# A change to a kernel

A Trainium2 kernel in raw Bass. Each change is traced through the code before it is run; then its result is given, and at the end why.

## The inputs

From the reference program:

~~~python
kernel_name = 'mk_gnn_resnorm_d2_gnn_r8_118ed0'
~~~

The reference program's inputs, by name, type and shape:

~~~text
x: float32 [6250, 256]
src: int32 [106250]
dst: int32 [106250]
edge_weight: float32 [106250]
edge_weight_n2: float32 [106250]
L0_gnn_gamma: float32 [256]
L0_gnn_beta: float32 [256]
L0_gnn_W_in: float32 [256, 256]
L0_gnn_b_in: float32 [256]
L0_gnn_W_out: float32 [256, 256]
L0_gnn_b_out: float32 [256]
L0_gnn_W_x2i: float32 [512, 512]
L0_gnn_b_x2i: float32 [512]
L0_gnn_W_h2h: float32 [256, 512]
L1_gnn_weight: float32 [256, 256]
L1_gnn_bias: float32 [256]
~~~

## The kernel

This version passes the check below. Parts that the changes do not touch are left out, as marked.

~~~python
import concourse.bass as bass
import concourse.mybir as mybir
from contextlib import ExitStack
P = 128
N, D, E = 6250, 256, 106250
NT = -(-N // P)
NTP = NT + 1
FULL = N // P
TAIL = N - FULL * P
CPG = 4
GE = CPG * P
NG = -(-(E // GE + NT) // 8) * 8
NG_PLAIN = -(-(-(-E // GE)) // 8) * 8
NC = NG * CPG
NM = NG_PLAIN * CPG
NX = NC - NM
UR = 256
NU = E // UR + NT
RW = 4
SUMS = 258
MW = 260
MROWS = NG * GE
SPAN = 6
SPANS = FULL // SPAN
FIRST = 18
# ... lines 26 to 31 stand in the diff
GATHERED = NG_PLAIN
FREED = GATHERED - LAST_ROWS
UNIT_BITS = 9
FIRST_END = E // GE
EPS = 1e-5
F32 = mybir.dt.float32
BF16 = mybir.dt.bfloat16
I32 = mybir.dt.int32
ALU = mybir.AluOpType
ACT = mybir.ActivationFunctionType
AX = mybir.AxisListType
class Chain:
    def __init__(self, engine, semaphore, base=0):
        self.engine, self.semaphore, self.base, self.n = engine, semaphore, base, 0
    def __call__(self, instruction):
        instruction.then_inc(self.semaphore, 1)
        self.n += 1
        self.engine.wait_ge(self.semaphore, self.base + self.n)
def need(engine, semaphore, value):
    if not isinstance(value, int) or value > 0:
        engine.wait_ge(semaphore, value)
def is_tile(t):
    return not isinstance(t, int) or 0 <= t < NT
def over_tiles(engine, step, after=0, lag=1, turn=2):
    peeled = -(-lag // turn)
    for t in range(turn * peeled):
        step(t, t % turn)
    with engine.Fori(peeled, FULL // turn) as i:
        for s in range(turn):
            step(turn * i + s, s)
    for t in range(FULL, FULL + 1 + after):
        step(t, t % turn)
def gnn_program(nc, x, src, dst, edge_weight, edge_weight_n2, gamma, beta, w_in, b_in, w_out, b_out,
                w_x2i, b_x2i, w_h2h, w_l1, b_l1, out):
    ctx = ExitStack()
    with ctx:
# ... lines 68 to 75 left out
        S = Semaphores()
        const_rows = dram("const_rows", [2, 2 * D])
        x1_table = dram("x1_table", [NT * P, D])
        group_row = dram("group_row", [NG], I32)
# ... lines 80 to 89 left out
        def area(at, shape, dt=F32):
            n = 1
            for d in shape:
                n *= d
            v = work[:, at:at + n]
            if len(shape) == 2:
                v = v.rearrange("p (a b) -> p a b", b=shape[1])
            elif len(shape) == 3:
                v = v.rearrange("p (a b c) -> p a b c", b=shape[1], c=shape[2])
            return v if dt == F32 else v.bitcast(dt)
# ... lines 100 to 103 left out
        mask_i, scan_i = mask.bitcast(I32), scan.bitcast(I32)
# ... lines 105 to 113 left out
        slot, src_id = slot_f.bitcast(I32), src_f.bitcast(I32)
        raw_si, raw_di = area(0, [NC], I32), area(NC, [NC], I32)
        raw_place = slot_f
        raw = [area(2 * NC, [NC]), half_unit, area(X_AT - 2 * NC, [NC]), area(X_AT - NC, [NC])]
# ... lines 118 to 122 left out
        back_id = wh[:, :, :].rearrange("p k n -> p (k n)").bitcast(I32)[:, 0:2 * NU]
# ... lines 124 to 143 left out
        aligi = aligi.bitcast(I32)
        free_row = tile_tabs[0:1, 0:FREED].bitcast(I32)
# ... lines 146 to 149 left out
        part_wins = sb("part_wins", [1, PARTS // 4], I32)
        two_dests = sb("two_dests", [1, NU // 2], I32)
        dlow, dhigh = sb("dlow", [P, 2]), sb("dhigh", [P, 2])
        dlowi, dwini = sb("dlowi", [P, 2], I32), sb("dwini", [P, 2], I32)
        wide, widest = sb("wide", [P, 2]), sb("widest", [P, 1])
        flag = sb("flag", [1, 1], I32)
        low_tab = sb("low_tab", [1, NG], I32)
        low_two = sb("low_two", [1, NG // 2], I32)
        four_wins = sb("four_wins", [1, NU // 4], I32)
        wins_f = part_c(11)[0:1, 0:NU // 4]
        parts_f = part_c(11)[0:1, 2 * P:2 * P + PARTS // 4]
        pair_row = sb("pair_row", [1, NU // 2], I32)
        zeros = sb("zeros", [P, 1, MW])
        stage = sb("stage", [P, RING, CPG], I32)
        bn6, mv, rstd = sb("bn6", [P, 2, 6]), sb("mv", [P, 4, 2]), sb("rstd", [P, 4, 1])
        mv_all, rstd_all = kept[:, 0:2 * NT].rearrange("p (t k) -> p t k", k=2), kept[:, 2 * NT:3 * NT]
        big = area(0, [RING, CPG, MW])
        hot_at = RING * CPG * MW
        hot = area(hot_at, [2, CPG, P])
        hot_b = [area(hot_at + 1024 + k * GE, [CPG, P]) for k in range(2)] + [v.rearrange("p (a b) -> p a b", b=P) for v in (bio_b, bx_b)]
        hot_w = area(hot_at + 1024, [2, CPG, P])
        weighed = area(hot_at + 5440, [2, P])
        hot_ahead = area(hot_at + 4928, [GE])
        tab = area(hot_at + 2048, [RING, D])
        extra = hot_at + 3584
        cx, cg, ct = (area(extra + a, [n]) for a, n in ((0, D), (D, 3 * D), (4 * D, D)))
        pair = area(hot_at + 2048, [RING, 4, MW])
        gates_in = columns[:, 8 * D:8 * D + GATES * 4 * D].rearrange("p (k n) -> p k n", k=GATES)
        ub, gb = area(2048, [2, 2 * D]), area(3072, [2, 2 * D])
        st = area(hot_at, [2, 4, P])
        node_rows = area(hot_at + 2048, [2, D])
        result = wx[:, :, :].rearrange("p k (u d) -> p (k u) d", d=D)
        xn, hn = area(hot_at + 1024, [2, D]), area(hot_at + 1536, [2, D])
        shifted = area(hot_at + 1024, [2, 2 * D])
        mean_t = area(hot_at + 2048, [2, P])
        turned = area(hot_at + 1024, [4, 2, P])
        last_hot = [hot[:, k, :, :] for k in range(2)] + [area(hot_at + 2304 + k * GE, [CPG, P]) for k in range(LAST_HOTS - 2)]
# ... lines 187 to 192 stand in the diff
        shift_t, bio_t, w_t = area(X_AT + 2048, [2, P]), area(X_AT + 2304, [4, P]), area(X_AT + 2880, [8, P])
        const_row = xs[0:1, 2:4, :]
        in_sums = node_a[:, :, :].rearrange("p t d -> p (t d)").rearrange("p (k n) -> p k n", k=2)
        low_tiles = NTP // 2
        in_w_row = flat_c[0:1, low_tiles * MW:low_tiles * MW + NTP * P]
        in_w = sb("in_w", [P, NT])
        weight_tiles = upper[0:NT, :]
        neg_mean = in_w
        const_b = area(0, [2, 2 * D])
        def hot_flat(h):
            return hot[:, h, :, :].rearrange("p a b -> p (a b)")
        def halves(v):
            return v.rearrange("p (k n) -> p k n", k=2)
        def bank(name, n=1):
            return ctx.enter_context(nc.psum_tensor(name, [P, n * 2 * D], F32))
        banks23, banks67 = bank("ps23", 2), bank("ps67", 2)
        ps = [bank("ps0"), bank("ps1")] + [banks23[:, k * 2 * D:(k + 1) * 2 * D] for k in range(2)] + [bank("ps4"), bank("ps5")]
        ps += [banks67[:, k * 2 * D:(k + 1) * 2 * D] for k in range(2)]
        unit, picked = banks23[:, 0:NM], banks67[:, 0:NM]
        numbers_in, numbers_out = banks67[:, NM:NM + P], ps[6][:, D + P:2 * D]
        def tile_of(table, t, d=D):
            return table[:, bass.ds(t, 1), 0:d].rearrange("p o d -> p (o d)")
        def row_view(v):
            return v.rearrange("(o n) -> o n", o=1)
        edges = ((src, raw_si, "ends_loaded"), (dst, raw_di, "ends_loaded"),
                 (edge_weight, raw[2], "weight_loaded"), (edge_weight_n2, raw[3], "weight_loaded"))
        PLAIN, ALL = NG_PLAIN // RING, NG // RING
        PAIRS = NU // 2
        def pairs_of(g):
            done = [(n * PAIRS + RING * (PLAIN - FIRST) - 1) // (RING * (PLAIN - FIRST)) for n in (g - RING * FIRST, g + 1 - RING * FIRST)]
            return list(range(max(done[0], 0), min(done[1], PAIRS)))
        PACKED = NTP // 2
        LOW_BITS, WIN_BITS = 13, 6
        RANKED = 14
        RANKS_T = 3
# ... lines 228 to 238 left out
        XPAIRS = FULL // 2
        X_SHIFT = 1 + XPAIRS // RING
# ... lines 241 to 251 left out
        def batch(b):
            return range(b * RING, min((b + 1) * RING, NT))
        message_units = messages.rearrange("(n p j) c -> n p (j c)", p=P, j=UR // P)
        def units_of(engine, q):
            v = engine.value_load(pair_row[0:1, bass.ds(q, 1)]).with_bounds(min_val=0, max_val=(NU - NT) * (1 + (1 << UNIT_BITS)))
            return [(v & ((1 << UNIT_BITS) - 1)).with_bounds(min_val=0, max_val=NU - NT),
                    (v >> UNIT_BITS).with_bounds(min_val=0, max_val=NU - NT)]
        def scales_of(g):
            return [b for b in range(BATCHES) if batch(b)[-1] in finals_of(g - 1, FINAL_LAG)]
        block = ctx.enter_context(nc.Block())
        @block.sync
        def _(sp):
            sp.wait_ge(S["pads_set"], 1)
            full2 = (E - P * GE) // GE
            even = full2 // 16 * 16
            for a, to, loaded in edges:
                v = to.rearrange("p (h q) -> p h q", h=2)
                rows = a[0:(P + full2) * GE].rearrange("(g q) -> g q", q=GE)
                sp.dma_start(v[:, 0, :], rows[0:P, :]).then_inc(S[loaded], 16)
                sp.dma_start(v[0:even, 1, :], rows[P:P + even, :]).then_inc(S[loaded], 16)
            sp.wait_ge(S["flagged"], 1)
            general = nc.sync.value_load(flag[0:1, 0:1], min_val=0, max_val=1)
            with sp.If(general):
                sp.wait_ge(S["re_empty"], 1)
                for g in range(NG // 16):
                    sp.dma_start(records[g * 16 * GE:(g + 1) * 16 * GE, :].rearrange("(p q) k -> p (q k)", p=P),
                                 rec[:, 0:16 * GE // P, :].rearrange("p q k -> p (q k)")).then_inc(S["re_cleared"], 16)
                sp.wait_ge(S["re_put"], 16 * NC)
                rv = records.rearrange("(h g q) k -> h g (q k)", h=2, q=GE)
                for hh in range(2):
                    sp.dma_start(reload[:, hh, :, :].rearrange("p q k -> p (q k)"), rv[hh]).then_inc(S["re_loaded"], 16)
            sp.wait_ge(S["lows"], 1)
            sp.dma_start(group_row.rearrange("(h g) -> g h", h=2), dlowi[:, :],
                         allow_slow_non_contiguous=True).then_inc(S["low_tabs"], 16)
            sp.wait_ge(S["low_tabs"], 16)
            sp.dma_start(low_tab[:, :], row_view(group_row)).then_inc(S["low_tabs"], 16)
# ... lines 288 to 294 stand in the diff
                x_load(q, q % RING)
            for q in range(XPAIRS):
                need(sp, S["x_used"], XPAIRS - RING + q + 1 if q < RING else 0)
                need(sp, S["x_sq_used"], q - RING + 1)
                x_load(q, q % RING)
            sp.wait_ge(S["const_made"], 1)
            sp.dma_start(const_rows.rearrange("(o k) n -> o (k n)", o=1), const_row.rearrange("p k n -> p (k n)")).then_inc(S["const_moved"], 16)
            sp.wait_ge(S["const_moved"], 16)
            def out_loads(g, s):
                need(sp, S["out_mm"], g - RING + 1)
                r = nc.sync.value_load(low_tab[0:1, bass.ds(g, 1)]).with_bounds(min_val=0, max_val=N - P)
                sp.dma_start(tab[:, s, :], x[bass.ds(r, P), :]).then_inc(S[f"out_load{s}"], 16)
            def out_turn(i, first=False):
                for s in range(RING):
                    out_loads(RING * i + s, s)
                    if first and s == 1:
                        sp.wait_ge(S["prep_mm"], 4)
                        sp.dma_start(cx, x[0:P, :]).then_inc(S["cx_loaded"], 16)
                        sp.wait_ge(S["slots_ready"], 1)
                        sp.dma_start(in_w_row.rearrange("p (k d) -> p k d", d=D),
                                     zeros[0:1, :, 0:D].broadcast_to([1, NTP * P // D, D])).then_inc(S["row_cleared"], 16)
                    if s == (3 if first else 2) and is_tile(i):
                        sp.wait_ge(S["c_h"], i + 1)
                        sp.wait_ge(S["c_turned"], i + 1)
                        if isinstance(i, int) and i + 1 == FULL:
                            sp.dma_start(cx[0:TAIL, :], x[FULL * P:N, :]).then_inc(S["cx_loaded"], 16)
                        elif is_tile(i + 1):
                            sp.dma_start(cx, x[bass.ds((i + 1) * P, P), :]).then_inc(S["cx_loaded"], 16)
                    if s == 3 and is_tile(i):
                        sp.wait_ge(S["c_sum"], i + 1)
                        sp.dma_start(gate_rows[bass.ds(i * P, P), :], cg).then_inc(S["c_stored"], 16)
            out_turn(0, first=True)
            for i in range(1, FULL - 1):
                out_turn(i)
            for i in range(FULL - 1, PLAIN):
                out_turn(i)
# ... lines 331 to 338 left out
            with sp.If(general):
                for k in range(RING):
                    sp.wait_ge(S[f"sent{k}"], 16 * CPG * ALL)
            def back_load(q, k):
                need(sp, S["back_mm"], 2 * (q - RING + 1))
                need(sp, S["back_kept"], 2 * (q - RING + 1))
                units = units_of(nc.sync, q)
                for u in range(2):
                    sp.dma_start(pair[:, k, 2 * u:2 * u + 2, :].rearrange("p j c -> p (j c)"),
                                 message_units[bass.ds(units[u], 1), :, :].rearrange("o p c -> p (o c)")).then_inc(S[f"back_load{k}"], 16)
            for k in range(RING):
                back_load(k, k)
            sp.wait_ge(S["row_kept"], 16)
            sp.dma_start(weight_tiles, weight_row.rearrange("(t p) -> t p", p=P)).then_inc(S["row_back"], 16)
            for i in range(1, PAIRS // RING):
                for k in range(RING):
                    back_load(RING * i + k, k)
            def gates_load(t, s):
                need(sp, S["gate_sums"], t - GATES + 1)
                need(sp, S["xn_made"], t - GATES + 1)
                sp.dma_start(gates_in[:, s, 0:3 * D], gate_rows[bass.ds(t * P, P), :]).then_inc(S[f"gates_load{s}"], 16)
                if isinstance(t, int) and t == FULL:
                    sp.dma_start(gates_in[0:TAIL, s, 3 * D:4 * D], x[FULL * P:N, :]).then_inc(S[f"gates_load{s}"], 16)
                else:
                    sp.dma_start(gates_in[:, s, 3 * D:4 * D], x[bass.ds(t * P, P), :]).then_inc(S[f"gates_load{s}"], 16)
            sp.wait_ge(S["w_turned"], 1)
            sp.dma_start(w1[:, :, :], w_l1.rearrange("(k p) n -> p k n", p=P)).then_inc(S["weights"], 16)
            sp.dma_start(b1_b[:, :], row_view(b_l1).broadcast_to([P, D])).then_inc(S["weights"], 16)
            sp.wait_ge(S["c_stored"], 16 * NT)
            sp.wait_ge(S["sums_done"], 1)
            sp.dma_start(const_b.rearrange("p k n -> p (k n)"),
                         const_rows.rearrange("(o k) n -> o (k n)", o=1).broadcast_to([P, 4 * D])).then_inc(S["const_moved"], 16)
            def x1_store(k, n=SPAN):
                sp.wait_ge(S["rows_made"], k * SPAN + n)
                sp.dma_start(x1_table[bass.ds(k * (SPAN * P), n * P), :].rearrange("(t p) d -> p t d", p=P),
# ... lines 374 to 379 stand in the diff
                    if s == SPAN - 1:
                        x1_store(i - 3)
            gates_load(FULL, 0)
            for k in range(SPANS - 3, SPANS - 1):
                x1_store(k)
            x1_store(SPANS - 1, SPAN - 2)
            sp.wait_ge(S["rows_made"], NT)
# ... lines 387 to 399 stand in the diff
            sp.wait_ge(S["result_stored0"], 16 * (BATCHES // 2 + 2))
            sp.wait_ge(S["result_stored1"], 16 * (BATCHES // 2))
        @block.gpsimd
        def _(pool):
            link = Chain(pool, S["constants"])
            nc.gpsimd.memset(ones[:, :], 1.0)
            link(nc.gpsimd.memset(ident[:, :], 0.0))
            link(nc.gpsimd.affine_select(out=ident[:, :], in_=ident[:, :], compare_op=ALU.not_equal, fill=1.0,
                                         base=0, pattern=[[-1, P]], channel_multiplier=1))
            link(nc.gpsimd.affine_select(out=upper[:, :], in_=ones[:, :], compare_op=ALU.is_gt, fill=0.0,
                                         base=0, pattern=[[1, P]], channel_multiplier=-1))
            nc.gpsimd.memset(zeros[:, :, :], 0.0)
            nc.gpsimd.memset(eps_c[:, :], EPS)
            nc.gpsimd.iota(iota[:, :], [[1, P]], base=0, channel_multiplier=0, allow_small_or_imprecise_dtypes=True)
            nc.gpsimd.iota(iota_u, [[UR, NU]], base=0, channel_multiplier=0, allow_small_or_imprecise_dtypes=True)
            nc.gpsimd.iota(pcol[:, :], [[0, 1]], base=0, channel_multiplier=1, allow_small_or_imprecise_dtypes=True)
            nc.gpsimd.iota(iota_w[:, :], [[1, NTP]], base=0, channel_multiplier=0,
                           allow_small_or_imprecise_dtypes=True).then_inc(S["constants"], 2)
            pool.wait_ge(S["flagged"], 1)
            general = nc.gpsimd.value_load(flag[0:1, 0:1], min_val=0, max_val=1)
            with pool.If(general):
                pool.wait_ge(S["re_cleared"], 16 * (NG // 16))
                with pool.Fori(0, NC // RING) as i:
                    pool.wait_ge(S["re_staged"], i + 1)
                    pool.sem_inc(S["may"], 1)
                    for j in range(RING):
                        nc.gpsimd.indirect_dma_start(
                            out=records, out_offset=bass.IndirectOffsetOnAxis(ap=stage[:, j, 0:1], axis=0),
                            in_=rec_put[:, j, :], in_offset=None, bounds_check=NG * GE - 1, oob_is_err=False).then_inc(S["re_put"], 16)
            def gather(s, ids):
                for j in range(CPG):
                    nc.gpsimd.indirect_dma_start(
                        out=big[:, s, j, 0:D], out_offset=None, in_=x,
                        in_offset=bass.IndirectOffsetOnAxis(ap=ids[:, j:j + 1], axis=0)).then_inc(S[f"in_rows{s}"], 16)
            def scatter(s, ids):
                for j in range(CPG):
                    nc.gpsimd.indirect_dma_start(
                        out=messages, out_offset=bass.IndirectOffsetOnAxis(ap=ids[:, j:j + 1], axis=0),
                        in_=big[:, s, j, :], in_offset=None).then_inc(S[f"sent{s}"], 16)
# ... lines 439 to 453 left out
                        pool.sem_inc(S["may"], 1)
                        scatter(s, stage[:, s, :])
                for k in range(RING):
                    pool.wait_ge(S[f"sent{k}"], 16 * CPG * ALL)
            for g in range(RING * FIRST, NG_PLAIN):
                if g < RING * (FIRST + 1):
                    pool.wait_ge(S[f"sent{g % RING}"], 16 * CPG * PLAIN)
                else:
                    pool.wait_ge(S["in_mm"], g - RING + 1)
                gather(g % RING, of_group(src_id, g))
            with pool.If(general):
                with pool.Fori(PLAIN, ALL) as i:
                    for s in range(RING):
                        pool.wait_ge(S["in_staged"], RING * (i - PLAIN) + s + 1)
                        pool.sem_inc(S["may"], 1)
                        gather(s, stage[:, s, :])
            def x_and_new(t, s):
                pool.wait_ge(S["gates_made"], t + 1)
                need(pool, S["e_y"], t - 1)
                pool.sem_inc(S["may"], 1)
                new = gb[:, s % 2, D:2 * D]
                nc.gpsimd.tensor_tensor(hn[:, s % 2, :], gates_in[:, s % GATES, 2 * D:3 * D], new, ALU.subtract).then_inc(S["hn_made"], 1)
                nc.gpsimd.tensor_tensor(xn[:, s % 2, :], new, gates_in[:, s % GATES, 3 * D:4 * D], ALU.add).then_inc(S["xn_made"], 1)
                y = tile_of(node_c, t)
                pool.wait_ge(S["hn_made"], t + 1)
                nc.gpsimd.tensor_tensor(y, hn[:, s % 2, :], gb[:, s % 2, 0:D], ALU.mult).then_inc(S["e_m"], 1)
                pool.wait_ge(S["xn_made"], t + 1)
                pool.wait_ge(S["e_m"], t + 1)
                pool.sem_inc(S["may"], 1)
                nc.gpsimd.tensor_tensor(y, y, xn[:, s % 2, :], ALU.add).then_inc(S["e_y"], 1)
            over_tiles(pool, x_and_new, turn=SPAN)
            pool.wait_ge(S["x1_stored"], 16 * (SPANS + 1))
            pool.sem_inc(S["may"], 1)
            pool.wait_ge(S["back_kept"], 2 * PAIRS)
            pool.sem_inc(S["may"], 1)
            for g in range(GATHERED):
                k = g % LAST_ROWS
                if g >= LAST_ROWS:
# ... lines 492 to 499 stand in the diff
            rest = E - (P + full2) * GE
            act.wait_ge(S["pads_set"], 1)
            even = full2 // 16 * 16
            for a, to, loaded in edges:
                v = to.rearrange("p (h q) -> p h q", h=2)
                act.dma_start(v[even:full2, 1, :],
                              a[(P + even) * GE:(P + full2) * GE].rearrange("(g q) -> g q", q=GE)).then_inc(S[loaded], 16)
                act.dma_start(v[full2:full2 + 1, 1, 0:rest],
                              a[(P + full2) * GE:E].rearrange("(g q) -> g q", g=1)).then_inc(S[loaded], 16)
            act.wait_ge(S["constants"], 5)
            nc.scalar.activation(node_a[:, CLEARED:NTP, :], zeros[:, :, 0:D].broadcast_to([P, NTP - CLEARED, D]),
                                 ACT.Copy).then_inc(S["sums_cleared"], 1)
            act.wait_ge(S["weight_loaded"], 16 * 8)
            for d, s in ((wio[:, :, 0:D], w_in.rearrange("(k p) n -> p k n", p=P)),
                         (wio[:, :, D:2 * D], w_out.rearrange("(k p) n -> p k n", p=P)),
                         (wx[:, :, :], w_x2i.rearrange("(k p) n -> p k n", p=P)),
                         (wh[:, :, :], w_h2h.rearrange("(k p) n -> p k n", p=P)),
                         (gamma_b[:, :], row_view(gamma).broadcast_to([P, D])),
                         (beta_b[:, :], row_view(beta).broadcast_to([P, D])),
                         (bio_b[:, 0:D], row_view(b_in).broadcast_to([P, D])),
                         (bio_b[:, D:2 * D], row_view(b_out).broadcast_to([P, D])),
                         (bx_b, row_view(b_x2i).broadcast_to([P, 2 * D]))):
                act.dma_start(d, s).then_inc(S["weights"], 16)
            act.wait_ge(S["flagged"], 1)
            general = nc.scalar.value_load(flag[0:1, 0:1], min_val=0, max_val=1)
            def x_square(q, s, p=P, n=2):
                act.wait_ge(S["x_shifted"], q + 1)
                act.sem_inc(S["may"], 1)
                nc.scalar.activation(xs[0:p, s, 0:n * D], xs[0:p, s, 0:n * D], ACT.Square).then_inc(S["x_sq"], 1)
            def in_scale(i, s):
                act.wait_ge(S[f"in_rows{s}"], (i + 1) * 16 * CPG)
                for j in range(CPG):
                    last = nc.scalar.activation(big[:, s, j, 0:D], big[:, s, j, 0:D], ACT.Copy,
                                                scale=carried[:, bass.ds((RING * i + s) * CPG + j, 1), 1])
                last.then_inc(S["in_scaled"], 1)
# ... lines 535 to 547 left out
            for i in range(1, X_SHIFT):
                scale_turn(i)
            for i in range(X_SHIFT, X_SHIFT + XPAIRS // RING):
                for s in range(RING):
                    in_scale(i, s)
                    x_square(RING * (i - X_SHIFT) + s, s)
            x_square(XPAIRS, 0, TAIL, 1)
            scale_turn(X_SHIFT + XPAIRS // RING)
# ... lines 556 to 566 left out
            def constants():
                act.wait_ge(S["prep_mm"], 3)
                act.wait_ge(S["x_sq_used"], XPAIRS + 1)
# ... lines 570 to 608 left out
            def keep(q, k):
                v = nc.scalar.value_load(two_dests[0:1, bass.ds(q, 1)]).with_bounds(min_val=0, max_val=(CPG // 2 * PARTS - 1) * (1 + (1 << UNIT_BITS)))
                to = [(v & ((1 << UNIT_BITS) - 1)).with_bounds(min_val=0, max_val=CPG // 2 * PARTS - 1),
                      (v >> UNIT_BITS).with_bounds(min_val=0, max_val=CPG // 2 * PARTS - 1)]
                units = units_of(nc.scalar, q)
                act.wait_ge(S["back_rel"], q + 1)
                for u in range(2):
                    need(act, S["back_kept"], 2 * q + u)
                    nc.scalar.activation(back_ids[:, bass.ds(units[u], 1), :].rearrange("p o j -> p (o j)"),
                                         pair[:, k, 2 * u:2 * u + 2, D + 3], ACT.Copy)
                    nc.scalar.activation(back_units[:, bass.ds(to[u], 1), :, :].rearrange("p o j k -> p (o j) k"),
                                         pair[:, k, 2 * u:2 * u + 2, D + 1:D + 3], ACT.Copy).then_inc(S["back_kept"], 1)
            back_units = back.rearrange("p (n j) k -> p n j k", j=2)
            back_ids = back_id.rearrange("p (n j) -> p n j", j=2)
# ... lines 623 to 634 left out
            act.wait_ge(S["back_kept"], 2 * PAIRS)
# ... lines 636 to 640 left out
                    act.sem_inc(S["may"], 1)
# ... lines 642 to 656 left out
                act.sem_inc(S["may"], 1)
# ... lines 658 to 661 left out
            with act.Fori(2, SPANS) as i:
# ... lines 663 to 666 left out
            for t in range(FULL, FULL + 4):
                gates_step(t, t % 2)
                if t == FULL + 1:
                    deviation(SPANS - 2)
            nc.scalar.activation(rstd[:, 0, :], eps_c[:, :], ACT.Sqrt)
            deviation(SPANS - 1, SPAN + 1)
# ... lines 673 to 720 left out
        def _(pe):
# ... lines 722 to 729 left out
            general = nc.tensor.value_load(flag[0:1, 0:1], min_val=0, max_val=1)
# ... lines 731 to 736 left out
                        pe.wait_ge(S["re_copied"], n)
                    for j in range(CPG):
                        last = nc.tensor.transpose(ps[6][:, j * P:(j + 1) * P], by_chunk(raw[n // 2])[:, n % 2, j, :], ident[:, :])
                    last.then_inc(S["re_turned"], 1)
                place_sums(S["re_counted"], S["re_sums"])
                pe.wait_ge(S["re_copied"], 9)
                for j in range(CPG):
                    last = nc.tensor.transpose(ps[6][:, j * P:(j + 1) * P], by_chunk(raw[0])[:, 1, j, :], ident[:, :])
                last.then_inc(S["re_turned"], 1)
            pe.wait_ge(S["edges_final"], 1)
            def turn(to, v, half, turned):
                for j in range(CPG):
                    last = nc.tensor.transpose(to[:, j * P:(j + 1) * P], by_chunk(v)[:, half, j, :], ident[:, :])
                last.then_inc(turned, 1)
            for n in range(2):
                turn(ps[6 + n], raw[0], n, S["columns_turned"])
            for n in range(4):
                need(pe, S["weights_copied"], n - 1)
                turn(ps[4 + n % 2], raw[2 + n // 2], n % 2, S["weights_turned"])
            pe.wait_ge(S["lows"], 1)
            for n in range(2, 6):
                pe.wait_ge(S["columns_copied"], n - 1)
                turn(ps[6 + n % 2], (raw_place, raw[1])[n // 2 - 1], n % 2, S["columns_turned"])
            def in_mm(i, s):
                g, h = RING * i + s, s % 2
                pe.wait_ge(S["in_scaled"], g + 1)
                pe.wait_ge(S["in_hot"], g + 1)
                need(pe, S["in_added"], g - 1)
                for k in range(2):
                    for j in range(CPG):
                        last = nc.tensor.matmul(ps[4 + h][:, k * P:(k + 1) * P], big[:, s, j, k * P:(k + 1) * P],
                                                hot[:, h, j, :], start=j == 0, stop=j == CPG - 1)
                last.then_inc(S["in_mm"], 1)
            def in_turn(i, after=None):
                for s in range(RING):
                    in_mm(i, s)
# ... lines 773 to 779 stand in the diff
                nc.tensor.matmul(ps[1][:, :], ones[:, :], xs[:, (s - 2) % RING, :], start=isinstance(i, int) and i == X_SHIFT and s == 2,
                                 stop=False).then_inc(S["x_sq_used"], 1)
            def first_square_sums(i, s):
                if s >= 2:
                    x_square_sum(i, s)
            def last_square_sums(i, s):
                if s < 2:
                    x_square_sum(i, s)
                elif s == 2:
                    pe.wait_ge(S["x_sq"], XPAIRS + 1)
                    nc.tensor.matmul(ps[1][:, 0:D], ones[0:TAIL, :], xs[0:TAIL, 0, 0:D], start=False, stop=True).then_inc(S["x_sq_used"], 1)
            in_turn(0)
            in_turn(1, x_sum)
            for i in range(2, 1 + XPAIRS // RING):
                in_turn(i, x_sum)
            pe.wait_ge(S["xt_loaded"], 16)
            nc.tensor.matmul(ps[0][:, 0:D], ones[0:TAIL, :], xt[0:TAIL, :], start=False, stop=True).then_inc(S["x_sum"], 1)
            in_turn(X_SHIFT, first_square_sums)
            def tile_sums():
                pe.wait_ge(S["counted"], 2)
                nc.tensor.matmul(ps[6][0:1, 0:NU], ones[0:NT, 0:1], mask[0:NT, 0:NU], start=True, stop=True)
                nc.tensor.matmul(ps[2][0:1, 0:FREED], ones[0:NT, 0:1], mask[0:NT, NU:NU + FREED], start=True, stop=True)
                nc.tensor.matmul(ps[3][0:1, 0:PARTS], ones[0:NT, 0:1], scan[0:NT, 0:PARTS], start=True, stop=True).then_inc(S["place_sums"], 1)
            for i in range(X_SHIFT + 1, RANKED - 1):
                in_turn(i, x_square_sum)
                if i == APART:
                    place_sums(S["counted"], S["place_sums"])
                if i == APART + 1:
                    tile_sums()
            in_turn(RANKED - 1, last_square_sums)
            def turn_affine():
                pe.wait_ge(S["x_var"], 3)
                for k in range(2):
                    nc.tensor.transpose(ps[0][:, k * P:(k + 1) * P], scale_b[:, k * P:(k + 1) * P], ident[:, :])
                for k in range(2):
                    last = nc.tensor.transpose(ps[0][:, (2 + k) * P:(3 + k) * P], mean_b[:, k * P:(k + 1) * P], ident[:, :])
# ... lines 816 to 919 left out
            def back_mm(q, k):
                pe.wait_ge(S["back_hot"], q + 1)
                for u in range(2):
# ... lines 923 to 926 left out
                    last.then_inc(S["back_mm"], 1)
            for q in pairs_of(RING * FIRST):
                back_mm(q, q % RING)
            in_mm(FIRST, 0)
            for g in range(RING * FIRST + 1, NG_PLAIN):
                if g == WEIGHTS_AT:
                    pe.wait_ge(S["row_back"], 16)
# ... lines 934 to 936 left out
                for q in pairs_of(g):
                    back_mm(q, q % RING)
# ... lines 939 to 968 left out
            def second_turn(i, after=None):
                for s in range(RING):
# ... lines 971 to 973 left out
                    rows = nc.tensor.value_load(slot_row[0:1, g:g + 1], min_val=1, max_val=GATHERED)
                    k = (rows & (LAST_ROWS - 1)).with_bounds(min_val=0, max_val=LAST_ROWS - 1)
                    pe.wait_ge(S["second_landed"], rows)
                    for j in range(CPG):
                        last = nc.tensor.matmul(ps[g % LAST_SUMS][:, 0:D], last_hot[h][:, j, :],
                                                last_rows[:, bass.ds(k, 1), j * D:(j + 1) * D].rearrange("p o d -> p (o d)"),
# ... lines 980 to 1037 left out
        def _(dve):
# ... lines 1039 to 1067 left out
            general = V.value_load(flag[0:1, 0:1], min_val=0, max_val=1)
# ... lines 1069 to 1160 left out
            def stage_in(g, s):
                V.tensor_copy(stage[:, s, :], src_id[:, bass.ds(g * CPG, CPG)]).then_inc(S["in_staged"], 1)
            dve.sem_inc(S["edges_final"], 1)
            def copy_columns(n, to):
                hh = n % 2
                dve.wait_ge(S["columns_turned"], n + 1)
                V.tensor_copy(to[:, hh * NC // 2:(hh + 1) * NC // 2].rearrange("p (g j) -> p g j", j=CPG),
                              ps[6 + hh][:, :].rearrange("p (j g) -> p g j", j=CPG)).then_inc(S["columns_copied"], 1)
            for n in range(2):
                copy_columns(n, win_b)
            dve.wait_ge(S["columns_copied"], 2)
            link(V.tensor_scalar(src_id, win_b, float(N - 1), None, ALU.min))
            dve.sem_inc(S["sources_made"], 1)
            low_high()
            link(V.tensor_scalar(dlow[:, :], dlow[:, :], float(N - P), None, ALU.min))
            link(V.tensor_copy(dlowi[:, :], dlow[:, :]))
            for hh in range(2):
                c = slice(hh * GE, (hh + 1) * GE)
                last = V.tensor_scalar(raw_place[:, c], raw[1][:, c], dlow[:, hh:hh + 1], None, ALU.subtract)
            link(last)
            dve.sem_inc(S["lows"], 1)
            for n in range(2, 6):
                copy_columns(n, (place, carried[:, :, 3])[n // 2 - 1])
            dve.wait_ge(S["columns_copied"], 6)
            link(V.tensor_copy(mask_i, win_b))
            link(V.tensor_scalar(mask_im, mask_im, 7, None, ALU.logical_shift_right))
            V.tensor_copy(win_m, mask_im)
            link(V.tensor_copy(carried[:, :, 2], win_b))
            V.memset(rank_m, 0.0)
            link(V.tensor_scalar(upper_m, win_m, float(PACKED), None, ALU.is_ge))
            link(V.scalar_tensor_tensor(half_win_m, upper_m, -float(PACKED), win_m, ALU.mult, ALU.add))
            V.tensor_copy(numbers_in, iota[:, :])
            link(V.tensor_scalar(unit, upper_m, 4095.0, 1.0, ALU.mult, ALU.add))
            def x_mean():
                dve.wait_ge(S["x_sum"], 1)
                mean_of(mean_b, ps[0])
# ... lines 1197 to 1203 stand in the diff
                return run
            def x_shift_last():
                dve.wait_ge(S["x_sq_used"], XPAIRS - RING + 1)
                V.tensor_tensor(xs[0:TAIL, 0, 0:D], xt[0:TAIL, :], mean_b[0:TAIL, :], ALU.subtract).then_inc(S["x_shifted"], 1)
            def x_variance():
                dve.wait_ge(S["x_sq_used"], XPAIRS + 1)
                mean_of(scale_b, ps[1])
                dve.sem_inc(S["x_var"], 1)
            def x_affine():
                dve.wait_ge(S["x_var"], 2)
                link(V.reciprocal(scale_b[:, :], scale_b[:, :]))
                dve.wait_ge(S["weights"], LOADS_W)
                link(V.tensor_tensor(scale_b[:, :], scale_b[:, :], gamma_b[:, :], ALU.mult))
                link(V.tensor_tensor(mean_b[:, :], mean_b[:, :], scale_b[:, :], ALU.mult))
                link(V.tensor_tensor(mean_b[:, :], beta_b[:, :], mean_b[:, :], ALU.subtract))
                dve.sem_inc(S["x_var"], 1)
            def keep_affine():
                dve.wait_ge(S["affine_turned"], 1)
                V.tensor_copy(dev[:, :], ps[0][:, 0:D].rearrange("p (k n) -> p k n", k=2)[:, :, 0])
                link(V.tensor_copy(shift_t, halves(ps[0][:, D:2 * D])))
                dve.sem_inc(S["affine_kept"], 1)
            def add_biases():
                dve.wait_ge(S["prep_mm"], 1)
                V.tensor_tensor(bio_b, bio_b, ps[1][:, :], ALU.add)
                V.tensor_tensor(bx_b, bx_b, ps[2][:, :], ALU.add)
                for k in range(2):
                    last = V.tensor_scalar(wh[:, k, :], wh[:, k, :], dev[:, k:k + 1], None, ALU.mult)
                link(last)
                dve.sem_inc(S["biases"], 1)
            def scale_product(c):
                dve.wait_ge(S["prep_mm"], 3 + c)
                for k in range(2):
                    last = V.tensor_scalar(wx[:, 2 * c + k, :], ps[1 + 2 * k][:, :], dev[:, k:k + 1], None, ALU.mult)
                link(last)
                dve.sem_inc(S["w_scaled"], 1)
            def hot_in(g, s, numbers):
# ... lines 1240 to 1243 left out
            def two_lows(i, s):
                v = V.value_load(low_two[0:1, bass.ds(2 * i + s // 2, 1)]).with_bounds(min_val=0, max_val=((N - P) << LOW_BITS) + N - P)
                return [(v & ((1 << LOW_BITS) - 1)).with_bounds(min_val=0, max_val=N - P),
                        (v >> LOW_BITS).with_bounds(min_val=0, max_val=N - P)]
# ... lines 1248 to 1315 left out
            for i in range(1, X_SHIFT):
                in_turn(i, in_order(rank_steps(3 * i - 3) + rank_steps(3 * i - 2) + rank_steps(3 * i - 1)))
            x_mean()
            RANKS_X = 3 * (X_SHIFT - 1)
# ... lines 1320 to 1395 left out
            assert sum(BASES_IN.values()) == PACKED and BASED + 4 == FIRST - 2 and APART > X_SHIFT
# ... lines 1397 to 1409 left out
            for i in range(X_SHIFT, RANKED - 1):
# ... lines 1411 to 1509 left out
            with dve.If(general):
                sub = Chain(dve, S["re_base"], 2 * NTP)
                code, free = (bio_b[:, k * NX:(k + 1) * NX].bitcast(I32) for k in range(2))
# ... lines 1513 to 1542 left out
            def hot_back(q, k):
                dve.wait_ge(S["back_rel"], q + 1)
                need(dve, S["back_mm"], 2 * (q - RING + 1))
                V.tensor_tensor(hot_b[k], iota_ps[:, :].rearrange("p (o n) -> p o n", o=1).broadcast_to([P, CPG, P]),
                                pair[:, k, :, D + 2:D + 3].broadcast_to([P, CPG, P]), ALU.is_equal).then_inc(S["back_hot"], 1)
            def windows(n, of, table=four_wins):
                v = V.value_load(table[0:1, bass.ds(n, 1)]).with_bounds(min_val=0, max_val=1 << (4 * WIN_BITS))
                return [((v >> (WIN_BITS * u)) & ((1 << WIN_BITS) - 1)).with_bounds(min_val=0, max_val=NT) for u in of]
            def add_back(q, k, u, w):
                dve.wait_ge(S["back_mm"], 2 * q + u + 1)
# ... lines 1553 to 1582 left out
            tiles_i = bio_b[0:1, 0:NU].bitcast(I32)
# ... lines 1584 to 1624 left out
            dve.wait_ge(S["back_kept"], 2 * PAIRS)
            tiles_of = parts_i.bitcast(I32)
# ... lines 1627 to 1640 left out
                dve.sem_inc(S["may"], 1)
# ... lines 1642 to 1645 left out
                dve.sem_inc(S["may"], 1)
# ... lines 1647 to 1653 left out
                    dve.sem_inc(S["may"], 1)
# ... lines 1655 to 1700 left out
            with dve.Fori(3, SPANS) as i:
# ... lines 1702 to 1711 left out
            for t in range(FULL, FULL + SPAN):
                if t == FULL + 2:
                    inverse(SPANS - 2)
                gates_step(t, t % 2)
                if t == FULL + 3:
                    dve.wait_ge(S["y_rstd"], SPANS - 1)
# ... lines 1718 to 1721 left out
            inverse(SPANS - 1, SPAN + 1)
            dve.wait_ge(S["y_rstd"], SPANS)
# ... lines 1724 to 1784 left out
                dve.sem_inc(S["may"], 1)
# ... lines 1786 to 1798 left out
            def second_turn(i):
                for s in range(RING):
                    g = RING * i + s
                    tile = V.value_load(tiles_of[:, g:g + 1]).with_bounds(min_val=0, max_val=NT)
# ... lines 1803 to 1817 left out
            dve.wait_ge(S["back_kept"], 2 * PAIRS)
# ... lines 1819 to 1891 left out
~~~

## The check

Each version is built for the chip and then run in the instruction-level simulator with its race detector on. The run must end, and the outputs must be finite and agree with the reference within bounds. A version can fail by a data race, a semaphore race, a deadlock, NaN or inf, wrong values, a read of memory that it has not written, or a refusal by the build. The simulator fills memory that was never written with NaN and refuses most reads of bytes that still belong to an earlier tile.

## Change 1, to the kernel above

~~~diff
--- before.py
+++ after.py
@@ -26,6 +26,7 @@
 GATES = 3
 RING = 4
 LAST_ROWS = 8
+BY_POOL = P - 1
 LAST_HOTS = 5
 LAST_SUMS = 4
 PARTS = E // GE + NT
@@ -187,6 +188,7 @@
         last_rows = arena[:, BACK_W:BACK_W + LAST_ROWS * CPG * D].rearrange("p (k c) -> p k c", k=LAST_ROWS)
         assert LAST_ROWS & LAST_ROWS - 1 == 0 and BACK_W <= 4 * D + NC and BACK_W + LAST_ROWS * CPG * D <= COLUMNS_W + 2048
         assert PARTS % (4 * RING) == 0 and PARTS <= NG
+        late_row = area(hot_at + 3840, [GATHERED * CPG], I32)[0:1, :]
         slot_row = low_tab[0:1, 0:PARTS]
         parts_i, parts_n = (area(hot_at + 4928 + k * PARTS, [PARTS])[0:1, :] for k in range(2))
         xs, xt = area(X_AT, [RING, 2 * D]), area(X_AT + 3904, [D])
@@ -288,7 +290,7 @@
             sp.wait_ge(S["low_tabs"], 32)
             def x_load(q, s):
                 sp.dma_start(xs[:, s, :].rearrange("p (t d) -> p t d", t=2),
-                             x[2 * q * P:(2 * q + 2) * P, :].rearrange("(t p) d -> p t d", p=P)).then_inc(S[f"xs_loaded{s}"], 16)
+                             x[2 * q * P:(2 * q + 2) * P, :].rearrange("(t p) d -> p t d", p=P)).then_inc(S[f"rows_loaded{s}"], 16)
             sp.dma_start(xt[0:TAIL, :], x[FULL * P:N, :]).then_inc(S["xt_loaded"], 16)
             for q in range(XPAIRS):
                 need(sp, S["x_used"], q - RING + 1)
@@ -374,6 +376,9 @@
                              node_c[:, bass.ds(k * SPAN, n), 0:D]).then_inc(S["x1_stored"], 16)
             for t in range(3 * SPAN):
                 gates_load(t, t % GATES)
+            sp.wait_ge(S["back_kept"], 2 * PAIRS)
+            sp.wait_ge(S["back_mm"], 2 * PAIRS)
+            sp.dma_start(late_row, back_id[BY_POOL:P, 0:GATHERED * CPG]).then_inc(S["row_back"], 16)
             with sp.Fori(3, SPANS) as i:
                 for s in range(SPAN):
                     gates_load(SPAN * i + s, s % GATES)
@@ -387,13 +392,26 @@
             rest = FULL - 2
             sp.dma_start(x1_table[rest * P:NT * P, :].rearrange("(t p) d -> p t d", p=P),
                          node_c[:, rest:NT, 0:D]).then_inc(S["x1_stored"], 16)
+            def last_row(g):
+                ids = [nc.sync.value_load(late_row[0:1, g * CPG + j:g * CPG + j + 1]).with_bounds(min_val=0, max_val=NT * P - 1)
+                       for j in range(CPG)]
+                for j in range(CPG):
+                    sp.dma_start(last_rows[BY_POOL:P, (g + 1) % LAST_ROWS, j * D:(j + 1) * D],
+                                 x1_table[bass.ds(ids[j], 1), :]).then_inc(S[f"rows_loaded{g % RING}"], 16)
+            sp.wait_ge(S["row_back"], 32)
+            sp.wait_ge(S["x1_stored"], 16 * (SPANS + 1))
+            for g in range(RING - 1):
+                last_row(g)
             for g in range(GATHERED):
                 sp.wait_ge(S[f"second_rows{g % LAST_ROWS}"], (g // LAST_ROWS + 1) * 16 * CPG)
+                sp.wait_ge(S[f"rows_loaded{g % RING}"], 16 * (2 * XPAIRS // RING + (g // RING + 1) * CPG))
                 sp.sem_inc(S["second_landed"], 1)
                 if 0 <= g - 3 < FREED:
                     done = nc.sync.value_load(free_row[0:1, g - 3:g - 2], min_val=1, max_val=LAST)
                     sp.wait_ge(S["second_mm"], done)
                     sp.sem_inc(S["second_freed"], 1)
+                if g + RING - 1 < GATHERED:
+                    last_row(g + RING - 1)
             sp.wait_ge(S["rows_made"], NT + NT - FULL + 2)
             for lo, hi in ((0, TAIL // 16 * 16), (TAIL // 16 * 16, TAIL)):
                 sp.dma_start(out[FULL * P + lo:FULL * P + hi, :], result[lo:hi, FULL % (2 * RING), :]).then_inc(S["result_stored0"], 16)
@@ -492,8 +510,8 @@
                     pool.wait_ge(S["second_freed"], g - LAST_ROWS + 1)
                 for j in range(CPG):
                     nc.gpsimd.indirect_dma_start(
-                        out=last_rows[:, (g + 1) % LAST_ROWS, j * D:(j + 1) * D], out_offset=None, in_=x1_table,
-                        in_offset=bass.IndirectOffsetOnAxis(ap=back_id[:, g * CPG + j:g * CPG + j + 1], axis=0)).then_inc(S[f"second_rows{k}"], 16)
+                        out=last_rows[0:BY_POOL, (g + 1) % LAST_ROWS, j * D:(j + 1) * D], out_offset=None, in_=x1_table,
+                        in_offset=bass.IndirectOffsetOnAxis(ap=back_id[0:BY_POOL, g * CPG + j:g * CPG + j + 1], axis=0)).then_inc(S[f"second_rows{k}"], 16)
         @block.scalar
         def _(act):
             full2 = (E - P * GE) // GE
@@ -773,7 +791,7 @@
                     if after:
                         after(i, s)
             def x_sum(i, s):
-                pe.wait_ge(S[f"xs_loaded{s}"], 16 * i)
+                pe.wait_ge(S[f"rows_loaded{s}"], 16 * i)
                 nc.tensor.matmul(ps[0][:, :], ones[:, :], xs[:, s, :], start=isinstance(i, int) and i == 1 and s == 0, stop=False).then_inc(S["x_used"], 1)
             def x_square_sum(i, s):
                 pe.wait_ge(S["x_sq"], RING * (i - X_SHIFT) + s - 1)
@@ -1197,7 +1215,7 @@
                 link(V.tensor_copy(ps[0][:, 0:D], mean_b[:, :]))
             def x_shift(i, s):
                 def run():
-                    dve.wait_ge(S[f"xs_loaded{s}"], 16 * (i - X_SHIFT + XPAIRS // RING + 1))
+                    dve.wait_ge(S[f"rows_loaded{s}"], 16 * (i - X_SHIFT + XPAIRS // RING + 1))
                     mean = ps[0][:, 0:D].rearrange("p (o d) -> p o d", o=1).broadcast_to([P, 2, D])
                     v = xs[:, s, :].rearrange("p (t d) -> p t d", t=2)
                     V.tensor_tensor(v, v, mean, ALU.subtract).then_inc(S["x_shifted"], 1)
~~~

### Trace

1. The hunks, in order.
- `BY_POOL = P - 1` = 127, a constant.
- `late_row`: an I32 view of partition 0 of `work`, GATHERED*CPG elements at `hot_at + 3840`.
- `x_load` now increments `rows_loaded{s}` instead of `xs_loaded{s}`.
- sync, after `gates_load` of tiles 0..17: waits on `back_kept` and `back_mm`, then a DMA from `back_id[127:128]` into `late_row`, on `row_back`.
- sync tail: `last_row(g)` does four value loads and four row DMAs into partition 127 of `last_rows`. It is primed for three groups, then runs three ahead, with an added wait on `rows_loaded{g % 4}` before `second_landed`.
- gpsimd: the indirect gather covers partitions 0..126 only.
- `x_sum` (tensor) and `x_shift` (vector) wait on the new semaphore name.

2. Constants. GE = 512 and E // GE = 207, so NG_PLAIN = 208, GATHERED = 208 and FREED = 200. FULL = 48, NT = 49, XPAIRS = 24, SPANS = 8, NU = 415 + 49 = 464 and PAIRS = 232. `hot_at` = 4*4*260 = 4160. `late_row` has 832 elements and `back_id` has 928 columns, so the slice 0:832 fits.

3. Does `late_row` overlap live data? It spans `hot_at` offsets 3840..4672.
- `last_hot` with LAST_HOTS 5 has three extra areas at 2304 + k*512, ending at exactly 3840. No overlap.
- `parts_i` and `hot_ahead` start at 4928, `parts_n` at 5184 and `weighed` at 5440. `node_rows`, `mean_t`, `xn`, `hn`, `turned` and `shifted` end by 2560. `ub`, `gb` and `const_b` lie below absolute 4160. All clear.
- `cg` (3840..4608) and `ct` (4608..4864) overlap, and so does `pair` (2048..6208). `pair` covers the whole range and comes later than `cg` and `ct`, so older tenants of the range had to be dead before `pair` was loaded there. For `cg`, `sp.wait_ge(S["c_stored"], 16 * NT)` is also passed.

4. Are all uses of `pair` over before the write of `late_row`? Its readers are `keep` on scalar, `hot_back` on vector and `back_mm` on tensor. `keep` counts `back_kept` twice per q, 464 in all, and `sp.wait_ge(S["back_kept"], 2 * PAIRS)` asks for 464. `back_mm` counts two per q, and its wait also asks for 464. `hot_back` is ordered through `pe.wait_ge(S["back_hot"], q + 1)` before each `back_mm`. The relabelling behind `back_rel` is awaited by `keep` and `hot_back`. The last `back_load` DMAs precede those consumers. Closed by the two new waits.

5. Is the source complete? `back_ids` is written by the first activation in `keep`, and the increment sits on the second. The Trainium skill's ScalarE page on activations gives pipelined evaluation; its queue statement (PSUM page) is that ScalarE is strict FIFO. `in_scale` likewise puts one increment on the last of four activations, whose results the tensor engine reads. The value 464 therefore covers all writes of `back_ids`.
Units run 0..NU-NT = 415, which is 416 units of two columns, or 832 columns: exactly the slice. 416*256 = 106496 = 208*512, so the padded plain groups fill the last unit and partition 127 has data in each. Whether an unprinted line alters `back_id` after `keep` cannot be read. The printed gpsimd gather waits on `x1_stored` and `back_kept` before its first group.

6. Could `row_back` be met by the wrong increment? The first DMA (`weight_tiles`) brings it to 16, and tensor waits for 16 at WEIGHTS_AT. The new DMA is issued after `gates_load(17)`, which needs `gate_sums` ≥ 15. Those increments come from the gate phase, after tensor's `g == WEIGHTS_AT` wait in the back loop. So the wait for 16 is passed before the second increment exists. The wait for 32 then takes both in full. Closed for the printed waits.

7. Do the inserted waits stall sync in a cycle? All `back_load` calls are issued earlier on sync, so `keep` and `back_mm` need nothing that sync issues later. Sync has also passed `sums_done`. The vector and scalar engines have `dve.wait_ge(S["back_kept"], 2 * PAIRS)` and the like before the gate phase. No cycle.

8. Semaphore base of `rows_loaded{s}`. `x_load` runs 24 pairs twice, 12 DMAs per s, giving 192. The base in the new wait is 16 * (2*24//4) = 192. The renamed waits keep their values: `x_sum` at i = 1 waits 16, at i = 6 waits 96; `x_shift` at i = X_SHIFT = 7 waits 112, at 12 waits 192. Every printed user of the old name is renamed. The `last_row` increments come long after these waits, since `x1_stored` depends on the statistics.

9. Two groups in flight on one semaphore? Prime: groups 0, 1, 2 on semaphores 0, 1, 2. At g = 0 the wait on semaphore 0 is 192 + 64 = 256, then group 3 is issued on semaphore 3. At g = 1 the wait is on semaphore 1, then group 4 goes on semaphore 0, whose group 0 has fully landed. Middle, g = 100: the wait on semaphore 0 is 16*(12 + 26*4) = 1856, then group 103 goes on semaphore 3, whose group 99 was awaited one trip before. Last, g = 207: semaphore 3 needs 16*(12 + 208) = 3520, and 52 groups of 64 plus 192 = 3520. Four DMAs share a semaphore inside a group, but only the full total is awaited, which fits the Trainium skill's DMA page on counting by 16.

10. Does `last_row` overwrite rows still read? Group h uses slot (h + 1) % 8, as the gpsimd gather does. At trip g, group g + 3 reuses the slot of group g - 5. Sync waits `second_mm` ≥ `done` for group g - 3 in the same trip, and did so for g - 5 two trips earlier. At g = 5, group 8 takes slot 1 of group 0, freed at trip 3. At g = 204, group 207 replaces group 199, handled at trip 202 (199 < FREED). Closed.

11. First writes into `last_rows`. The gpsimd engine starts after `x1_stored` ≥ 144 and `back_kept` ≥ 464. Sync waits the same 144 (eight span stores plus the rest store make nine) and has already passed `back_kept`. `x1_stored` follows `rows_made`, behind the last gate tile. `gates_in` begins at column 8*D of `columns`, and the assertion ends `last_rows` at `COLUMNS_W + 2048`. Closed.

12. Is the data read by the row DMAs valid? `x1_table` is complete at 144. Ids are bounded by NT*P - 1 = 6271 and the table has 6272 rows. The destination is [1, 256] on partition 127 and the source [1, 256], both F32, so no cast is needed on this HWDGE queue. `late_row` is I32 from I32.

13. Do readers see partition 127? The second matmul waits `second_landed`, and sync increments it only after both the gpsimd rows and its own row have landed. Gpsimd writes 0:127 and sync 127:128, so they are disjoint and cover all partitions. Operands `back_id[0:127, ...]` and `last_rows[0:127, ...]` match at 127 rows.

14. Does running ahead cause a hang? `last_row(g + 3)` comes after `second_landed` and `second_freed` of trip g, and group g + 3 is needed only at trip g + 3. Its loads wait on nothing. The extra wait in trip g is for DMAs already issued.

15. Weighing. No printed line yields a fault. The riskiest new access is the write of `late_row` over `pair`, closed by `sp.wait_ge(S["back_mm"], 2 * PAIRS)` with the `back_kept` wait. The remaining doubt is in unprinted lines: a late change to `back_id` or another wait on a renamed or shared semaphore. The forecast is a pass.

Verdict before the run: it passes the check (chance of passing: 82 in 100).

### Result

The version passed the check. It also gave the right result on a Trainium2 chip.

## Why change 1 passed

A near version failed with a semaphore race:

~~~text
SemaphoreRace: SP (I-6589) increments semaphore 155:second_rows0 from 64 to 80 and is not ordered after Pool (I-20870)'s wait for it >= 64, which can be met by Pool (I-20849) (incremented it to 16), Pool (I-20852) (incremented it to 32), Pool (I-20855) (incremented it to 48), Pool (I-20858) (incremented it to 64) and also by Pool (I-20852) (incremented it to 32), Pool (I-20855) (incremented it to 48), Pool (I-20858) (incremented it to 64) and this update: on hardware the wait may pass after either.
~~~

From that version to this one:

~~~diff
--- before.py
+++ after.py
@@ -291,5 +291,5 @@
             def x_load(q, s):
                 sp.dma_start(xs[:, s, :].rearrange("p (t d) -> p t d", t=2),
-                             x[2 * q * P:(2 * q + 2) * P, :].rearrange("(t p) d -> p t d", p=P)).then_inc(S[f"xs_loaded{s}"], 16)
+                             x[2 * q * P:(2 * q + 2) * P, :].rearrange("(t p) d -> p t d", p=P)).then_inc(S[f"rows_loaded{s}"], 16)
             sp.dma_start(xt[0:TAIL, :], x[FULL * P:N, :]).then_inc(S["xt_loaded"], 16)
             for q in range(XPAIRS):
@@ -398,11 +398,12 @@
                 for j in range(CPG):
                     sp.dma_start(last_rows[BY_POOL:P, (g + 1) % LAST_ROWS, j * D:(j + 1) * D],
-                                 x1_table[bass.ds(ids[j], 1), :]).then_inc(S[f"second_rows{g % LAST_ROWS}"], 16)
+                                 x1_table[bass.ds(ids[j], 1), :]).then_inc(S[f"rows_loaded{g % RING}"], 16)
             sp.wait_ge(S["row_back"], 32)
             sp.wait_ge(S["x1_stored"], 16 * (SPANS + 1))
-            for g in range(LAST_ROWS):
+            for g in range(RING - 1):
                 last_row(g)
             for g in range(GATHERED):
-                sp.wait_ge(S[f"second_rows{g % LAST_ROWS}"], (g // LAST_ROWS + 1) * 32 * CPG)
+                sp.wait_ge(S[f"second_rows{g % LAST_ROWS}"], (g // LAST_ROWS + 1) * 16 * CPG)
+                sp.wait_ge(S[f"rows_loaded{g % RING}"], 16 * (2 * XPAIRS // RING + (g // RING + 1) * CPG))
                 sp.sem_inc(S["second_landed"], 1)
                 if 0 <= g - 3 < FREED:
@@ -410,5 +411,6 @@
                     sp.wait_ge(S["second_mm"], done)
                     sp.sem_inc(S["second_freed"], 1)
-                    last_row(g - 3 + LAST_ROWS)
+                if g + RING - 1 < GATHERED:
+                    last_row(g + RING - 1)
             sp.wait_ge(S["rows_made"], NT + NT - FULL + 2)
             for lo, hi in ((0, TAIL // 16 * 16), (TAIL // 16 * 16, TAIL)):
@@ -790,5 +792,5 @@
                         after(i, s)
             def x_sum(i, s):
-                pe.wait_ge(S[f"xs_loaded{s}"], 16 * i)
+                pe.wait_ge(S[f"rows_loaded{s}"], 16 * i)
                 nc.tensor.matmul(ps[0][:, :], ones[:, :], xs[:, s, :], start=isinstance(i, int) and i == 1 and s == 0, stop=False).then_inc(S["x_used"], 1)
             def x_square_sum(i, s):
@@ -1214,5 +1216,5 @@
             def x_shift(i, s):
                 def run():
-                    dve.wait_ge(S[f"xs_loaded{s}"], 16 * (i - X_SHIFT + XPAIRS // RING + 1))
+                    dve.wait_ge(S[f"rows_loaded{s}"], 16 * (i - X_SHIFT + XPAIRS // RING + 1))
                     mean = ps[0][:, 0:D].rearrange("p (o d) -> p o d", o=1).broadcast_to([P, 2, D])
                     v = xs[:, s, :].rearrange("p (t d) -> p t d", t=2)
~~~

The easiest place to break was the completion count of the row DMAs for partition 127. Sync issues them, while gpsimd gathers the other 127 partitions. In the near version both engines increment `second_rows{g % LAST_ROWS}`, with one wait for `32 * CPG`, 128 in the first round. The message names SP's increment of `second_rows0` from 64 to 80, not ordered after a Pool wait for >= 64. That value can be met by four Pool increments, or by three of them and SP's. Pool's wait could thus pass with one of its own gathers unfinished. The gpsimd gather loop, which is printed in full, has no such wait in its source; only the message shows it.

In this version sync's rows increment `rows_loaded{g % RING}`, which only sync's DMAs raise, and `second_rows` goes back to gpsimd alone with `16 * CPG` per group. Sync waits for both before `sp.sem_inc(S["second_landed"], 1)`. Running `RING - 1` groups ahead keeps one group in flight per semaphore: at g = 0 sync waits for 192 + 64 = 256 on `rows_loaded0`, and group 4 increments it only at g = 1. The rule, that a value must be reachable by one set of increments, comes from the message; the Trainium skill's DMA page gives the same hazard for DMAs in flight sharing a semaphore.

The trace in hindsight. Step 9 closed the counts of `rows_loaded`: one group per semaphore, full totals, ending at 3520. Step 8 fixed the base of 192.

Step 13 covers the split of partitions but does not say that `second_rows` has a single incrementing engine, the very point on which the near version failed.

Steps 5, 6 and 7 rested partly on left-out lines: later changes to `back_id`, other users of `row_back`, and the vector and scalar bodies. The pass settles these for the simulator, and the chip run gave the right result too.

To carry over. To carry over to a case like this one: when a second engine takes over part of gpsimd's DMA stream, check that its completions do not raise a semaphore on which gpsimd still waits for partial counts, and that at most one group is in flight per semaphore where each group is awaited by its own count.
